# A change to a kernel

A Trainium2 kernel in raw Bass. Each change is traced through the code before it is run; then its result is given, and at the end why.

## The inputs

From the reference program:

~~~python
kernel_name = 'mk_adaln_d1_jaxref_r4_08cac4'
~~~

The reference program's inputs, by name, type and shape:

~~~text
L0_attn_X: float32 [2, 2048, 512]
L0_attn_S_n: float32 [2, 512]
L0_attn_W_Q: float32 [512, 512]
L0_attn_hh_b: float32 [512]
L0_attn_gn_weight: float32 [512]
L0_attn_gn_bias: float32 [512]
L0_ffn_lut: float32 [16]
L0_ffn_gate_idx: int32 [1376, 512]
L0_ffn_up_idx: int32 [1376, 512]
L0_ffn_down_idx: int32 [512, 1376]
L0_c: float32 [2, 512]
L0_wmod: float32 [512, 3072]
~~~

## The kernel

This version passes the check below. Parts that the changes do not touch are left out, as marked.

~~~python
from contextlib import ExitStack, contextmanager
import numpy as np
import concourse.bass as bass
from concourse import mybir
F32 = mybir.dt.float32
F16 = mybir.dt.float16
I32 = mybir.dt.int32
ALU = mybir.AluOpType
ACT = mybir.ActivationFunctionType
AX = mybir.AxisListType.X
RMAX = bass.bass_isa.ReduceOp.max
P = 128
BATCH, T, C = 2, 2048, 512
BLK = 512
A = BLK // P
K = C // P
NB = T // BLK
F = 1376
J = -(-F // P)
F_LAST = F - (J - 1) * P
GRP, GSZ = 32, 16
ROPE = 64
S = 2
G = BATCH * NB // S
LUT = 16
EPS = 1e-5
RSQRT_SEED = float(0x5F3759DF)
EXP1 = float(1 << 23)
SA, CA, GA, SB, CB, GB = range(6)
NCH = 3 * J
AHEAD = 4
SUMMED = AHEAD * NB + 6
POOL_PAIRS = 2
V, HALF, Q4 = LUT // 2, P // 2, P // 4
SPLIT = ((0, 0), (0, 1), (1, 0))
class Steps:
    def __init__(self, eng, sem):
        self.eng, self.sem, self.base, self.n = eng, sem, 0, 0
    def mark(self, ins):
        ins.then_inc(self.sem, 1)
        self.n += 1
    def wait(self):
        self.eng.wait_ge(self.sem, self.base + self.n)
    def step(self, ins):
        self.mark(ins)
        self.wait()
    @contextmanager
    def loop(self, first, end, per):
        start = self.base + self.n
        with self.eng.Fori(first, end) as i:
            self.base, self.n = start + (i - first) * per, 0
            yield i
            assert self.n == per, self.n
        self.base, self.n = start + (end - first) * per, 0
def reach(eng, sem, value):
    if not isinstance(value, int) or value > 0:
        eng.wait_ge(sem, value)
def build(nc, x, wq, hh_b, gn_w, gn_b, lut, idx, c_t, wmod, cos, sin, out):
    x2_dram = nc.dram_tensor("x2_dram", (BATCH, NB, P, A * C), F32, kind="Internal").ap()
    bias_dram = nc.dram_tensor("bias_dram", (BATCH, P, K * C), F32, kind="Internal").ap()
    x_toks = x.rearrange("b (m a p) n -> b m p a n", p=P, a=A)
    x2_rows = x2_dram.rearrange("b m p (q n) -> b m p q n", q=A)
    out_rows = out.rearrange("b (m p q) n -> b m p q n", p=P, q=A)
    with ExitStack() as ctx:
        def sb(name, shape, dt):
            return ctx.enter_context(nc.sbuf_tensor(name, shape, dt))
        def sem(name):
            return ctx.enter_context(nc.semaphore(name))
        w_all = sb("w_all", [P, 2 * NCH * BLK], F16)
        W = [w_all[:, h * NCH * BLK:(h + 1) * NCH * BLK] for h in range(2)]
        MOD_AT = (0, 8, NCH, 16, NCH + 16, NCH + 24)
        DIAG_AT = 24
        mod_w = [w_all[:, at * BLK:at * BLK + 2 * K * C].bitcast(F32).rearrange("p (k n) -> p k n", k=K)
                 for at in MOD_AT]
        diag = w_all[:, DIAG_AT * BLK:DIAG_AT * BLK + V * P].rearrange("p (v n) -> p v n", v=V)
# ... lines 76 to 78 left out
        H = work[:, 0:A * C].rearrange("p (a n) -> p a n", a=A)
        hq_all = work[:, A * C:2 * A * C].bitcast(F16)
        hq = [hq_all[:, h * K * BLK:(h + 1) * K * BLK].rearrange("p (k n) -> p k n", k=K) for h in range(2)]
        R = [sb(f"R{i}", [P, A * C], F32) for i in range(2)]
        xa = sb("xa", [P, A, C], F32)
        h32 = sb("h32", [P, 2, BLK], F32)
        sq = sb("sq", [P, 2, BLK], F32)
        WQ = [sb(f"WQ{h}", [P, K, C], F16) for h in range(2)]
        cosT = sb("cosT", [P, T // P * (ROPE // 2)], F32)
        sinT = sb("sinT", [P, T // P * (ROPE // 2)], F32)
        hhS = sb("hhS", [P, C], F32)
        gaB = sb("gaB", [P, BATCH, C], F32)
        gbB = sb("gbB", [P, BATCH, C], F32)
        sg = sb("sg", [P, S, BLK], F32)
        ident = sb("ident", [P, P], F32)
        vec = sb("vec", [P, 5, K, BATCH], F32)
        gnw = sb("gnw", [P, K], F32)
        gnb = sb("gnb", [P, K], F32)
        cT = sb("cT", [P, K, BATCH], F32)
        lutS = sb("lutS", [P, LUT], F32)
        lutH = sb("lutH", [P, 2, LUT], F32)
        lut16 = sb("lut16", [P, LUT], F16)
        lutQ = sb("lutQ", [P, 2, LUT // 2], F32)
        esel = sb("esel", [P, P // 2], F32)
        shift = sb("shift", [P, 1], F32)
# ... lines 104 to 106 left out
        ls = sb("ls", [P, 5, A], F32)
        gs = sb("gs", [P, 4, A * GRP], F32)
        col = sb("col", [P, 16], F32)
        hd = sb("hd", [P, S, BLK], F32)
        ps = ctx.enter_context(nc.psum_tensor("ps", [P, 8 * BLK], F32))
        def bank(i):
            return ps[:, i * BLK:(i + 1) * BLK]
        GU, TB, QY = (0, 1, 2, 3), (4, 5), (6, 7)
        def part(t, i):
            return t[:, i * BLK:(i + 1) * BLK]
# ... lines 117 to 119 left out
        idx16 = [hid[i][:, (LUT + 4) * BLK:(LUT + 6) * BLK].rearrange("p (h n) -> p h n", h=2) for i in range(2)]
        bias_rows = [h2[b].rearrange("p s k n -> p (s k n)").bitcast(F32) for b in range(BATCH)]
        idx_sel = [h32[:, i].bitcast(I32) for i in range(2)]
        bit = [sq[:, i].bitcast(I32) for i in range(2)]
        mask = [xa[:, i].bitcast(I32) for i in range(3)]
        pairs = [[part(work, g) for g in range(8)], [part(R[g // 4], g % 4) for g in range(8)]]
        (c_wqmax, c_wqall, c_sq, c_isq, c_s, c_is, c_sh, c_kappa, c_kappa2, c_e, c_tmp) = \
            (col[:, i:i + 1] for i in range(11))
        def idx_loaded(w, par):
            if isinstance(w, int) and w < SUMMED:
                return 16 * (w - par) + 32
            return 8 * (w - par) + 16 + 8 * SUMMED
        x_in = sem("x_in"); x_in_h = sem("x_in_h"); rows_in = [sem("rows_in0"), sem("rows_in1")]
        wq_in = sem("wq_in"); const_in = sem("const_in"); rope_in = sem("rope_in")
        mod_in = [sem(f"mod_in{s}") for s in range(6)]
        idx_in = [sem("idx_in0"), sem("idx_in1")]
        x2_out = sem("x2_out"); x2_rest = sem("x2_rest"); y_out = [sem("y_out0"), sem("y_out1")]
        id_zero = sem("id_zero"); id_ready = sem("id_ready"); wq_all = sem("wq_all")
        dstep = sem("dstep")
        silu_c = sem("silu_c"); vec_mm = sem("vec_mm"); row_mm = sem("row_mm")
        vec_ready = sem("vec_ready"); row_ready = sem("row_ready")
        wq_max = sem("wq_max"); wq_ready = sem("wq_ready")
        ln_stats = sem("ln_stats"); xn_ready = sem("xn_ready"); xt_ready = sem("xt_ready")
        h32_ready = sem("h32_ready"); hi_ready = sem("hi_ready"); lo_ready = sem("lo_ready")
        q_ready = sem("q_ready"); q_taken = sem("q_taken"); pre_tanh = sem("pre_tanh"); tanh_ready = sem("tanh_ready")
        centered = sem("centered"); squared = sem("squared"); sq_summed = sem("sq_summed")
        g_ready = sem("g_ready"); gt_ready = sem("gt_ready"); x2_ready = sem("x2_ready")
        lut_split = sem("lut_split"); esel_ready = sem("esel_ready"); diag_ready = sem("diag_ready")
        idx_used = sem("idx_used"); idx16_ready = sem("idx16_ready")
        onehot_ready = sem("onehot_ready"); w_sum = sem("w_sum")
# ... lines 150 to 156 left out
        SELECT_AFTER = [u * 7 // 4 for u in range(NCH - SUMMED)]
        LN_A = [0, 1, 2, 3, 8, 9, 10, 11]
        LN_B = [4, 5, 6, 7, 12, 13, 14, 15]
        R_A = [0, 1, 2, 3, 6, 7, 8, 9]
        R_D = [4, 5, 10, 11, 12, 13, 14, 15]
        @block.sync
        def _(sp):
            def load_x(src, m, tile=xa):
                reach(sp, xt_ready, K * m if tile is xa else 0)
                sp.dma_start(tile[:], src).then_inc(x_in if tile is xa else x_in_h, 16)
            def load_idx(w, par):
                if isinstance(w, int) and w < SUMMED:
                    reach(sp, idx16_ready, w - 1)
                    for d in range(2):
                        sp.dma_start(idx_sum[par][d * HALF:(d + 1) * HALF],
                                     idx[w].rearrange("(h p) n -> p h n", h=2)).then_inc(idx_in[par], 16)
                else:
                    reach(sp, idx_used, w - 1 - SUMMED)
                    sp.dma_start(idx_sel[par], idx[w] if isinstance(w, int) else
                                 idx[bass.ds(w, 1)].squeeze(0)).then_inc(idx_in[par], 16)
            def load_rows(r, src):
                sp.dma_start(R[r].rearrange("p (q n) -> p q n", q=A), src).then_inc(rows_in[r], 16)
            def rows_of_block(b, q):
                return x.rearrange("b (m p q) n -> b q p m n", p=P, q=A)[b, q]
            def x2_of_block(b, q):
                return x2_dram.rearrange("b m p (q n) -> b q p m n", q=A)[b, q]
            sp.dma_start(cT[:], c_t).then_inc(const_in, 16)
            sp.dma_start(lutS[:], lut.partition_broadcast(P)).then_inc(const_in, 16)
            sp.dma_start(hhS[:], hh_b.partition_broadcast(P)).then_inc(const_in, 16)
            sp.dma_start(gnw[:], gn_w).then_inc(const_in, 16)
            sp.dma_start(gnb[:], gn_b).then_inc(const_in, 16)
            wq_f32 = hid[0][:, 0:2 * K * C].bitcast(F32).rearrange("p (k n) -> p k n", k=K)
            mod_v = wmod.rearrange("(k p) (s n) -> s p k n", p=P, s=6)
            def load_mod(s):
                sp.dma_start(mod_w[s], mod_v[s]).then_inc(mod_in[s], 16)
            load_mod(SA)
            sp.dma_start(wq_f32, wq.rearrange("(k p) n -> p k n", p=P)).then_inc(wq_in, 16)
# ... lines 194 to 196 left out
            load_idx(1, 1)
            load_mod(GA)
            sp.dma_start(cosT[:], cos).then_inc(rope_in, 16)
            sp.dma_start(sinT[:], sin).then_inc(rope_in, 16)
            load_rows(0, rows_of_block(0, 0))
            for s in (SB, CB, GB):
                load_mod(s)
            for w in range(2, AHEAD):
                load_idx(w, w % 2)
            def store_bias(b):
                sp.wait_ge(bias_rows_ready, b + 1)
                sp.dma_start(bias_dram[b], bias_rows[b]).then_inc(bias_out, 16)
            for q in range(NB):
                if q == 0:
                    store_bias(0)
                if q + 1 < NB:
                    load_x(x_toks[0, q + 1], q + 1)
                    reach(sp, x2_out, 16 * q)
                    load_rows((q + 1) % 2, rows_of_block(0, q + 1))
                last = q == NB - 1
                for w in range(AHEAD * (q + 1), AHEAD * (q + 2) - last):
                    load_idx(w, w % 2)
                if last:
                    store_bias(1)
                if not last:
                    sp.wait_ge(x2_ready, K * (q + 1))
                    sp.dma_start(x2_of_block(0, q), R[q % 2].rearrange("p (q n) -> p q n", q=A)).then_inc(x2_out, 16)
                else:
                    for k in range(K):
                        sp.wait_ge(x2_ready, K * q + k + 1)
                        sp.dma_start(x2_rows[0, k][:, q], R[q % 2][:, k * C:(k + 1) * C]) \
                          .then_inc(x2_rest if k else x2_out, 16)
            sp.wait_ge(x2_out, 16 * NB)
# ... lines 230 to 242 left out
            def load_ffn_block(blk):
                load_x(x2_rows[blk // NB, blk % NB], LN_B[blk])
            def out_rows_of(g, s, first):
                blk = g * S + s
                with sp.Fori(first, first + A // 2) as q:
                    sp.wait_ge(o_ready, blk * A + q + 1)
                    sp.dma_start(out_rows[blk // NB, blk % NB, :, bass.ds(q, 1), :].squeeze(1),
                                 R[R_D[blk] % 2][:, bass.ds(q * C, C)]).then_inc(y_out[R_D[blk] % 2], 16)
            def down_io(g):
                for s in range(S):
                    out_rows_of(g, s, 0)
                    if g + 1 < G and s == 0:
                        load_ffn_block((g + 1) * S + 1)
                    if g == 0 and s == 1:
                        load_x(x_toks[1, 0], LN_A[NB])
                    if g == 1 and s == 1:
                        load_ffn_block(3 * S)
                    out_rows_of(g, s, A // 2)
            def load_down_rows(g, s):
                blk = g * S + s
                if g >= 2:
                    sp.wait_ge(y_out[R_D[blk] % 2], 16 * A * (blk // 2))
                load_rows(R_D[blk] % 2, x2_rows[blk // NB, blk % NB])
            for g in range(G):
# ... lines 267 to 269 left out
                if g == 1:
                    for q in range(NB):
# ... lines 272 to 282 left out
                        sp.dma_start(x2_of_block(1, q), R[R_A[n] % 2].rearrange("p (q n) -> p q n", q=A)) \
                          .then_inc(x2_out, 16)
                    sp.wait_ge(x2_out, 16 * BATCH * NB)
                    load_ffn_block(2 * S)
                for s in range(S):
                    load_down_rows(g, s)
                down_io(g)
            for r in range(2):
                sp.wait_ge(y_out[r], 16 * A * BATCH * NB // 2)
        @block.gpsimd
        def _(pool):
# ... lines 294 to 308 left out
            def split_lo(m, hi, lo):
                for k in range(K):
                    pool.wait_ge(hi_ready, K * m + k + 1)
                    nc.gpsimd.tensor_tensor(lo[:, k], h32[:, k % 2], hi[:, k], ALU.subtract).then_inc(lo_ready, 1)
            def some_pairs(w, par):
                pool.wait_ge(bit_ready, w - SUMMED + 1)
                pool.wait_ge(w_built, w - 1)
                for g in range(POOL_PAIRS):
                    ins = nc.gpsimd.tensor_scalar(pairs[par][g], bit[par], lutD[:, g:g + 1],
                                                  lutS[:, 2 * g:2 * g + 1], ALU.mult, ALU.add)
                ins.then_inc(pool_pairs, 1)
            def table_lo(w, par):
                pool.wait_ge(w_hi, w - SUMMED + 1)
                hi, lo = (W[h][:, bass.ds(w * BLK, BLK)] for h in range(2))
                nc.gpsimd.tensor_tensor(lo, pairs[par][0], hi, ALU.subtract).then_inc(w_built, 1)
            def add_bias_rows(n, b):
                r = R_A[n] % 2
                pool.wait_ge(rows_in[r], 16 * (R_A[n] // 2 + 1))
                pool.wait_ge(bias_out, 16 * (b + 1))
                nc.gpsimd.dma_start(R[r][:], bias_dram[b], accum_op=ALU.add).then_inc(rows_added[r], 16)
# ... lines 329 to 358 left out
        def _(act):
            def norm(m, x_=xa):
                act.wait_ge(ln_stats, m + 1)
                for a in range(A):
                    ins = nc.scalar.activation(x_[:, a], x_[:, a], ACT.Identity,
                                               bias=ls[:, 3, a:a + 1], scale=ls[:, 2, a:a + 1])
                ins.then_inc(xn_ready, 1)
            def affine(m, scale, shift, b, dest, dest_free, banks=TB, halves=(0, 1)):
                for k2 in (2 * h for h in halves):
                    for k in (k2, k2 + 1):
                        act.wait_ge(xt_ready, K * m + k + 1)
                        reach(act, lo_ready, K * m + max(k - 1, 0))
                        nc.scalar.activation(h32[:, k % 2], bank(banks[k % len(banks)]), ACT.Identity,
                                             bias=vec[:, shift, k, b:b + 1], scale=vec[:, scale, k, b:b + 1]) \
                          .then_inc(h32_ready, 1)
                    for k in (k2, k2 + 1):
                        act.wait_ge(h32_ready, K * m + k + 1)
                        if k == 0:
                            dest_free()
                        nc.scalar.activation(dest[:, k], h32[:, k % 2], ACT.Copy).then_inc(hi_ready, 1)
            def tanh(n, a):
                act.wait_ge(pre_tanh, A * n + a + 1)
                nc.scalar.activation(H[:, a], H[:, a], ACT.Tanh, scale=c_isq).then_inc(tanh_ready, 1)
            def square(n, a):
                act.wait_ge(centered, A * n + a + 1)
                reach(act, sq_summed, A * n + max(a - 1, 0))
                nc.scalar.activation(sq[:, a % 2], H[:, a], ACT.Square).then_inc(squared, 1)
            def silu(g, j, s):
                u = (g * J + j) * S + s
                act.wait_ge(gu_ready, u + 1)
                reach(act, hd_ready, u - 1)
                nc.scalar.activation(sg[:, s], bank(GU[2 * s]), ACT.Silu, scale=c_is).then_inc(silu_ready, 1)
            def silu_last(g, s):
                u = (g * J + J - 1) * S + s
                act.wait_ge(gu_ready, u + 1)
                reach(act, hd_ready, u - 1 + s)
                y = s * HALF
                nc.scalar.activation(sg[HALF:P, s], bank(GU[2 * s])[0:HALF], ACT.Silu, scale=c_is[HALF:P])
                nc.scalar.activation(sg[y + Q4:y + 2 * Q4, 0], bank(GU[1])[y:y + Q4], ACT.Silu,
                                     scale=c_is[y:y + Q4]).then_inc(silu_ready, 1)
            def hid_hi(g, j, s):
                u = (g * J + j) * S + s
                act.wait_ge(hd_ready, u + 1)
                nc.scalar.activation(hid[0][:, bass.ds((j * S + s) * BLK, BLK)], hd[:, s], ACT.Copy) \
                  .then_inc(hid_hi_ready, 1)
            def half_idx(w, par):
                reach(act, onehot_ready, w - 1)
                act.wait_ge(idx_in[par], (w - par) * 16 + 32)
                nc.scalar.activation(idx16[par], idx_sum[par], ACT.Identity, bias=shift[:]).then_inc(idx16_ready, 1)
            def summed_out(w, par):
                act.wait_ge(w_sum, w + 1)
                for half in range(2):
                    rows = slice(half * HALF, (half + 1) * HALF)
                    for h in range(2):
                        ins = nc.scalar.activation(W[h][rows, bass.ds(w * BLK, BLK)],
                                                   bank(GU[2 * par + half])[h * HALF:(h + 1) * HALF], ACT.Copy)
                ins.then_inc(w_built, 1)
            def pair_tables(w, par):
                act.wait_ge(bit_ready, w - SUMMED + 1)
                act.wait_ge(w_built, w - 1)
                for g in range(POOL_PAIRS, 8):
                    ins = nc.scalar.activation(pairs[par][g], bit[par], ACT.Identity,
                                               bias=lutS[:, 2 * g:2 * g + 1], scale=lutD[:, g:g + 1])
                ins.then_inc(pairs_ready, 1)
            act.wait_ge(const_in, 80)
            nc.scalar.activation(cT[:], cT[:], ACT.Silu).then_inc(silu_c, 1)
            def make_bias(b):
                for k in range(K):
                    ins = nc.scalar.activation(bias_rows[b][:, k * C:(k + 1) * C], gaB[:, b], ACT.Copy,
                                               scale=gnb[:, k:k + 1])
                ins.then_inc(bias_rows_ready, 1)
            act.wait_ge(lut_split, 1)
            half_idx(0, 0)
            half_idx(1, 1)
            norm(0)
            act.wait_ge(vec_ready, 1)
            affine(0, CA, SA, 0, hq[0], lambda: None)
            act.wait_ge(row_ready, 1)
            make_bias(0)
            half_idx(2, 0)
            def attn_block(q, last):
                w = AHEAD * q
                tanh(q, 0)
                half_idx(w + 3, 1)
                tanh(q, 1); square(q, 0); tanh(q, 2); square(q, 1)
                if not last:
                    norm(q + 1)
                tanh(q, 3)
                summed_out(w, 0)
                square(q, 2); square(q, 3)
                if not last:
                    half_idx(w + 4, 0)
                summed_out(w + 1, 1)
                if not last:
                    affine(q + 1, CA, SA, 0, hq[0], lambda: act.wait_ge(q_ready, A * q + A))
                    half_idx(w + 5, 1)
                else:
                    half_idx(w + 4, 0)
                summed_out(w + 2, 0)
                if last:
                    half_idx(w + 5, 1)
                summed_out(w + 3, 1)
                half_idx(w + 6, 0)
# ... lines 462 to 464 left out
            attn_block(NB - 1, True)
            act.wait_ge(bias_out, 16 * BATCH)
            w = AHEAD * NB
            half_idx(w + 3, 1)
# ... lines 469 to 471 left out
            half_idx(w + 5, 1)
            act.wait_ge(vec_ready, 2)
            summed_out(w + 2, 0)
            norm(LN_B[0])
# ... lines 476 to 493 left out
            def gate_units(g, first, end):
                with act.Fori(first, end) as j:
                    for s in range(S):
                        silu(g, j, s)
                        hid_hi(g, j, s)
            def gate_units_last(g):
                for s in range(S):
                    silu_last(g, s)
                    hid_hi(g, J - 1, s)
            for g in range(G):
                if g == 1:
# ... lines 505 to 508 left out
                    def attn_unit_silu(q, i):
                        silu(g, 2 + 2 * q + i // S, i % S)
                    def attn_unit_hi(q, i):
                        hid_hi(g, 2 + 2 * q + i // S, i % S)
                    def attn_block(q, last):
                        n, m = NB + q, LN_A[NB] + q
                        tanh(n, 0); tanh(n, 1); square(n, 0); tanh(n, 2); square(n, 1)
                        if not last:
                            norm(m + 1)
                        tanh(n, 3)
                        attn_unit_silu(q, 0)
                        square(n, 2)
                        attn_unit_silu(q, 1)
                        for h in range(2):
                            if not last:
                                affine(m + 1, CA, SA, 1, hq[0], lambda: act.wait_ge(q_ready, A * n + A), halves=(h,))
                            if h == 0:
                                square(n, 3)
                        attn_unit_hi(q, 0); attn_unit_hi(q, 1)
                        for i in range(2, 2 * S):
                            attn_unit_silu(q, i); attn_unit_hi(q, i)
# ... lines 530 to 542 left out
        def _(dve):
# ... lines 544 to 546 left out
            def alone():
                v.memset(col[:, 15:16], 0.0)
            def rsqrt(x_, t_, y_, masks_par=None):
                steps.mark(v.tensor_scalar(y_.bitcast(I32), x_.bitcast(I32), -0.5, RSQRT_SEED, ALU.mult, ALU.add))
                for i in range(9):
                    if masks_par is not None and i < V:
                        entry_mask(masks_par, i)
                    steps.wait()
                    if i % 3 == 0:
                        ins = v.tensor_tensor(t_, y_, y_, ALU.mult)
                    elif i % 3 == 1:
                        ins = v.scalar_tensor_tensor(t_, t_, -0.5, x_, ALU.mult, ALU.mult)
                    else:
                        ins = v.scalar_tensor_tensor(y_, t_, 1.5, y_, ALU.add, ALU.mult)
                    steps.mark(ins)
                steps.wait()
            def stats(m, x_=xa):
                if x_ is xa:
                    late = not isinstance(m, int) or m > LN_B[1]
                    dve.wait_ge(x_in, 16 * m + (0 if late else 16))
                else:
                    dve.wait_ge(x_in_h, 16)
                for a in range(A):
                    ins = v.bn_stats(st[:, a], x_[:, a])
                step(ins)
                alone()
                for a in range(A):
                    ins = v.bn_aggr(mv[:, a], st[:, a])
                step(ins)
                reach(dve, xn_ready, m)
                step(v.tensor_scalar(ls[:, 0], mv[:, :, 1], EPS, None, ALU.add))
                rsqrt(ls[:, 0], ls[:, 1], ls[:, 2])
                v.scalar_tensor_tensor(ls[:, 3], mv[:, :, 0], -1.0, ls[:, 2], ALU.mult, ALU.mult) \
                 .then_inc(ln_stats, 1)
            def rope_relu(n, q, a):
                reach(dve, pre_tanh, A * n + a)
                dve.wait_ge(q_ready, A * n + a + 1)
                Q = bank(QY[a % 2])
# ... lines 585 to 593 left out
                v.tensor_tensor(rot2[:, 0], rot2[:, 0], tmp2[:, 1], ALU.subtract)
                step(v.tensor_tensor(rot2[:, 1], rot2[:, 1], tmp2[:, 0], ALU.add))
                v.scalar_tensor_tensor(H[:, a, ROPE:], Q[:, ROPE:], 0.0, hhS[:, ROPE:], ALU.max, ALU.add) \
                 .then_inc(q_taken, 1)
                v.scalar_tensor_tensor(H[:, a, 0:ROPE], gs2[:, 0:ROPE], 0.0, hhS[:, 0:ROPE],
                                       ALU.max, ALU.add).then_inc(pre_tanh, 1)
            def center(n, a):
                dve.wait_ge(tanh_ready, A * n + a + 1)
                Hg = H[:, a].rearrange("p (g e) -> p g e", e=GSZ)
                sums = gs[:, 0, a * GRP:(a + 1) * GRP]
                step(v.tensor_reduce(sums, Hg, axis=AX, op=ALU.add))
                v.scalar_tensor_tensor(Hg, sums.unsqueeze(2).broadcast_to((P, GRP, GSZ)), -1.0 / GSZ, Hg,
                                       ALU.mult, ALU.add) \
                 .then_inc(centered, 1)
            def sum_squares(n, a):
                dve.wait_ge(squared, A * n + a + 1)
                v.tensor_reduce(gs[:, 1, a * GRP:(a + 1) * GRP], sq[:, a % 2].rearrange("p (g e) -> p g e", e=GSZ),
                                axis=AX, op=ALU.add).then_inc(sq_summed, 1)
            def group_scale(n, b, masks_par=None):
                dve.wait_ge(sq_summed, A * n + A)
                step(v.tensor_scalar(gs[:, 1], gs[:, 1], 1.0 / GSZ, EPS, ALU.mult, ALU.add))
                rsqrt(gs[:, 1], gs[:, 2], gs[:, 3], masks_par)
                r = gs[:, 3].rearrange("p (a g) -> p a g", a=A)
                ga = vec[:, GA, :, b].unsqueeze(2).broadcast_to((P, A, GRP))
                step(v.tensor_tensor(r, r, ga, ALU.mult))
                Hg = H.rearrange("p a (g e) -> p (a g) e", e=GSZ)
                v.tensor_tensor(Hg, Hg, gs[:, 3].unsqueeze(2).broadcast_to((P, A * GRP, GSZ)), ALU.mult) \
                 .then_inc(g_ready, 1)
            def residual(n, r):
                dve.wait_ge(rows_added[r], 16 * (n // 2 + 1))
                for k in range(K):
                    Rk = R[r][:, k * C:(k + 1) * C]
                    dve.wait_ge(gt_ready, K * n + k + 1)
                    v.scalar_tensor_tensor(Rk, bank(TB[k % 2]), gnw[:, k:k + 1], Rk, ALU.mult, ALU.add) \
                     .then_inc(x2_ready, 1)
            def masks(w, par):
                masks_free(w)
                for v_ in range(V):
                    entry_mask(par, v_)
            def masks_free(w):
                reach(dve, w_sum, w - 1)
                dve.wait_ge(idx16_ready, w + 1)
            def entry_mask(par, v_):
                ins = v.tensor_scalar(onehot[par][:, v_], idx16[par], float(v_), None, ALU.is_equal)
                if v_ == V - 1:
                    ins.then_inc(onehot_ready, 1)
            def low_bit(w, par):
                dve.wait_ge(idx_in[par], idx_loaded(w, par))
                v.tensor_scalar(bit[par], idx_sel[par], 1, None, ALU.bitwise_and).then_inc(bit_ready, 1)
            def build_chunk(w, par, more=True):
                for i in range(3):
                    ins = v.tensor_scalar(mask[i], idx_sel[par], 2 << i, None, ALU.bitwise_and)
# ... lines 646 to 658 left out
            def hidden(g, j, s):
                u = (g * J + j) * S + s
                reach(dve, hid_ready, u - 1)
                dve.wait_ge(silu_ready, u + 1)
                v.scalar_tensor_tensor(hd[:, s], bank(GU[2 * s + 1]), c_kappa, sg[:, s], ALU.mult, ALU.mult) \
                 .then_inc(hd_ready, 1)
            def hidden_last(g, s):
                u = (g * J + J - 1) * S + s
                reach(dve, hid_ready, u - 1)
                dve.wait_ge(silu_ready, u + 1)
                y = s * HALF + Q4
                v.scalar_tensor_tensor(hd[HALF:P, s], bank(GU[2 * s])[HALF:P], c_kappa[HALF:P], sg[HALF:P, s],
                                       ALU.mult, ALU.mult)
                v.scalar_tensor_tensor(hd[Q4:HALF, s], bank(GU[1])[y:y + Q4], c_kappa[y:y + Q4], sg[y:y + Q4, 0],
                                       ALU.mult, ALU.mult).then_inc(hd_ready, 1)
            def hid_lo(g, j, s):
                u = (g * J + j) * S + s
                dve.wait_ge(hid_hi_ready, u + 1)
                at = bass.ds((j * S + s) * BLK, BLK)
                v.tensor_tensor(hid[1][:, at], hd[:, s], hid[0][:, at], ALU.subtract).then_inc(hid_ready, 1)
            def down_out(g, s, q, b, par):
                d = (g * S + s) * A + q
                r = R_D[g * S + s] % 2
                dve.wait_ge(y_ready, d + 1)
                step(v.scalar_tensor_tensor(hd[:, par], bank(QY[par]), c_kappa2, gbB[:, b], ALU.mult, ALU.mult))
                Rq = R[r][:, bass.ds(q * C, C)]
                v.tensor_tensor(Rq, hd[:, par], Rq, ALU.add).then_inc(o_ready, 1)
            dve.wait_ge(const_in, 80)
            gs2 = gs[:, 2]
            def magnitude(dst, src):
                step(v.tensor_scalar(dst.bitcast(I32), src.bitcast(I32), 0x7FFFFFFF, None, ALU.bitwise_and))
            def exponent(dst, src, lowest, highest):
                step(v.tensor_scalar(dst.bitcast(I32), src.bitcast(I32), 0x7F800000, None, ALU.bitwise_and))
                step(v.tensor_scalar(dst.bitcast(I32), dst.bitcast(I32), lowest * EXP1, highest * EXP1,
                                     ALU.max, ALU.min))
            def field(dst, src, times, plus):
                step(v.tensor_scalar(dst.bitcast(I32), src.bitcast(I32), float(times), plus * EXP1,
                                     ALU.mult, ALU.add))
# ... lines 697 to 709 left out
            step(v.tensor_scalar(lut16[:], lutS[:], 1.0, None, ALU.mult))
            step(v.tensor_scalar(lutH[:, 0], lut16[:], 1.0, None, ALU.mult))
            step(v.tensor_tensor(lutH[:, 1], lutS[:], lutH[:, 0], ALU.subtract))
            for d in range(2):
                v.memset(shift[d * HALF:(d + 1) * HALF], -float(d * V))
# ... lines 715 to 722 left out
            dve.wait_ge(wq_all, 1)
            exponent(c_e, c_wqall, 60, 186)
            field(c_sq, c_e, -1, 264)
            field(c_isq, c_sq, -1, 254)
            v.tensor_scalar(hhS[:], hhS[:], c_sq, None, ALU.mult)
            step(v.tensor_scalar(wq_s, wq_f32, c_sq, None, ALU.mult))
            step(v.tensor_scalar(WQ[0].rearrange("p k n -> p (k n)"), wq_s, 1.0, None, ALU.mult))
            v.tensor_tensor(WQ[1].rearrange("p k n -> p (k n)"), wq_s, WQ[0].rearrange("p k n -> p (k n)"),
                            ALU.subtract).then_inc(wq_ready, 1)
            vps = bank(QY[1])[:, 0:5 * K * BATCH].rearrange("p (s k b) -> p s k b", s=5, k=K)
            gate_ps = bank(GU[3])[:, 0:5 * K * BATCH].rearrange("p (s k b) -> p s k b", s=5, k=K)
            def gate_of(dst, src, tmp, tmp2):
                v.tensor_scalar(tmp, src, 0.0, 2.0, ALU.is_ge, ALU.mult)
                magnitude(tmp2, src)
                step(v.tensor_scalar(tmp2, tmp2, 0.25, None, ALU.max))
                return v.scalar_tensor_tensor(dst, tmp, 1.0, tmp2, ALU.subtract, ALU.mult)
            dve.wait_ge(vec_mm, 1)
            v.tensor_copy(vec[:, SA], vps[:, SA])
            v.tensor_scalar(vec[:, CA], vps[:, CA], 1.0, None, ALU.add).then_inc(vec_ready, 1)
            dve.wait_ge(rope_in, 32)
            def gates_of_attn():
                dve.wait_ge(vec_mm, 2)
                flat = lambda t: t.rearrange("p k b -> p (k b)")
                step(gate_of(flat(vec[:, GA]), flat(gate_ps[:, GA]), gs[:, 3, 0:K * BATCH],
                             gs[:, 3, K * BATCH:2 * K * BATCH]))
                for b in range(BATCH):
                    dve.wait_ge(row_mm, b + 1)
                    step(gate_of(gaB[:, b], bank(GU[b]), hd[:, 0], hd[:, 1]))
                    ins = v.memset(col[:, 14:15], 0.0)
                ins.then_inc(row_ready, 1)
            masks(0, 0)
            gates_of_attn()
            def scales_of_ffn():
                dve.wait_ge(vec_mm, 3)
                v.tensor_copy(vec[:, SB], vps[:, SB])
                v.tensor_scalar(vec[:, CB], vps[:, CB], 1.0, None, ALU.add).then_inc(vec_ready, 1)
            def attn_block(q, half, last):
                w = AHEAD * q
                masks(w + 1, 1)
                rope_relu(q, q, 0); rope_relu(q, q, 1); center(q, 0); rope_relu(q, q, 2); center(q, 1)
                if not last:
                    stats(q + 1)
                rope_relu(q, q, 3)
                sum_squares(q, 0); center(q, 2); sum_squares(q, 1); center(q, 3)
                if not last:
                    masks(w + 2, 0)
                sum_squares(q, 2); sum_squares(q, 3)
                if last:
                    group_scale(q, 0)
                    masks(w + 2, 0)
                else:
                    masks_free(w + 3)
                    group_scale(q, 0, 1)
                    masks(w + 4, 0)
                if q == NB - 2:
                    scales_of_ffn()
                residual(q, half)
                if last:
                    masks(w + 3, 1)
                    masks(w + 4, 0)
            for q in range(NB):
                attn_block(q, q % 2, q == NB - 1)
            w = AHEAD * NB
            masks(w + 1, 1)
            masks(w + 2, 0)
            stats(LN_B[0])
            masks(w + 3, 1)
            stats(LN_B[1], H)
            masks(w + 4, 0)
            masks(w + 5, 1)
            for b in range(BATCH):
                dve.wait_ge(row_mm, BATCH + b + 1)
                step(gate_of(gbB[:, b], bank(QY[b]), hd[:, 0], hd[:, 1]))
            low_bit(SUMMED, SUMMED % 2)
            w = SUMMED
            for u in range(S * J):
                if u < S * (J - 1):
                    hidden(0, u // S, u % S)
                else:
                    hidden_last(0, u % S)
                if u in SELECT_AFTER:
                    build_chunk(w, w % 2, w + 1 < NCH)
# ... lines 805 to 809 left out
            def gate_units(g, first, end):
                with steps.loop(first, end, 0) as j:
                    for s in range(S):
                        hidden(g, j, s)
                        hid_lo(g, j, s)
            def gate_units_last(g):
                for s in range(S):
                    hidden_last(g, s)
                    hid_lo(g, J - 1, s)
# ... lines 819 to 823 left out
                    def attn_hidden(q, i):
                        hidden(g, 2 + 2 * q + i // S, i % S)
                    def attn_lo(q, i):
                        hid_lo(g, 2 + 2 * q + i // S, i % S)
                    def attn_block(q, half, last):
                        n, m = NB + q, LN_A[NB] + q
                        rope_relu(n, q, 0); rope_relu(n, q, 1); center(n, 0); rope_relu(n, q, 2); center(n, 1)
                        if not last:
                            stats(m + 1)
                        rope_relu(n, q, 3)
                        sum_squares(n, 0); center(n, 2); sum_squares(n, 1); center(n, 3)
                        attn_hidden(q, 0)
                        sum_squares(n, 2); sum_squares(n, 3)
                        attn_hidden(q, 1)
                        group_scale(n, 1)
                        attn_lo(q, 0); attn_lo(q, 1)
                        attn_hidden(q, 2); attn_lo(q, 2)
                        residual(n, half)
                        attn_hidden(q, 3); attn_lo(q, 3)
# ... lines 843 to 858 left out
        def _(pe):
            def transpose_x(m, a_blocks, x_=xa, banks=TB):
                pe.wait_ge(xn_ready, m + 1)
                for k in range(K):
                    if k == 0:
                        reach(pe, h32_ready, K * m)
                        reach(pe, x2_ready, K * a_blocks)
                    if k >= len(banks):
                        pe.wait_ge(h32_ready, K * m + k - 1)
                    for a in range(A):
                        ins = nc.tensor.transpose(bank(banks[k % len(banks)])[:, a * P:(a + 1) * P],
                                                  x_[:, a, k * P:(k + 1) * P], ident[:])
                    ins.then_inc(xt_ready, 1)
            def project(n, m, y_before):
                pe.wait_ge(lo_ready, K * (m + 1))
                reach(pe, o_ready, y_before)
                for a in range(A):
                    reach(pe, q_taken, A * n + max(a - 1, 0))
                    for k in range(K):
                        for i, (wp, hp) in enumerate(SPLIT):
                            ins = nc.tensor.matmul(bank(QY[a % 2]), hq[hp][:, k, a * P:(a + 1) * P], WQ[wp][:, k],
                                                   start=(k == 0 and i == 0), stop=(k == K - 1 and i == 2))
                    ins.then_inc(q_ready, 1)
            def transpose_g(n, m):
                pe.wait_ge(g_ready, n + 1)
                pe.wait_ge(h32_ready, K * (m + 1))
                for k in range(K):
                    if k >= 2:
                        pe.wait_ge(x2_ready, K * n + k - 1)
                    for a in range(A):
                        ins = nc.tensor.transpose(bank(TB[k % 2])[:, a * P:(a + 1) * P],
                                                  H[:, a, k * P:(k + 1) * P], ident[:])
                    ins.then_inc(gt_ready, 1)
            def sum_chunk(w, par, first=False):
                pe.wait_ge(onehot_ready, w + 1)
                reach(pe, w_built, w if first else w - 1)
                for half in range(2):
                    for v_ in range(V):
                        ins = nc.tensor.matmul(bank(GU[2 * par + half]), diag[:, v_], onehot[par][:, v_, half],
                                               start=v_ == 0, stop=v_ == V - 1)
                ins.then_inc(w_sum, 1)
            def gate_up(g, j, s):
                u = (g * J + j) * S + s
                reach(pe, hd_ready, u - 1)
                for t in range(2):
                    for k in range(K):
                        for i, (wp, hp) in enumerate(SPLIT):
                            at = (2 * j + t) * BLK + k * P
                            ins = nc.tensor.matmul(bank(GU[2 * s + t]), W[wp][:, bass.ds(at, P)], h2[hp][:, s, k],
                                                   start=(k == 0 and i == 0), stop=(k == K - 1 and i == 2))
                ins.then_inc(gu_ready, 1)
            def gate_up_last(g):
                X, Y = (2 * J - 2) * BLK, (2 * J - 1) * BLK
# ... lines 912 to 928 left out
            def down(g, s, q, par, first=False):
                d = (g * S + s) * A + q
                reach(pe, o_ready, d - 1 if g or s or par else d)
                for j in range(J):
                    if first and j == J - 1:
                        pe.wait_ge(hid_ready, (g + 1) * J * S - S + s + 1)
                    for i, (wp, hp) in enumerate(SPLIT):
                        at = (j * S + s) * BLK + q * P
                        w_at = (2 * J + j) * BLK
                        ins = nc.tensor.matmul(bank(QY[par]), hid[hp][:, bass.ds(at, P)], W[wp][:, w_at:w_at + BLK],
                                               start=(j == 0 and i == 0), stop=(j == J - 1 and i == 2))
                ins.then_inc(y_ready, 1)
            def mod_vec(sections, to=QY[1]):
                if sections[0] == SB:
                    pe.wait_ge(q_taken, A * (NB - 1))
                for s in sections:
                    pe.wait_ge(mod_in[s], 16)
                    for kb in range(K):
                        at = (s * K + kb) * BATCH
                        for k in range(K):
                            ins = nc.tensor.matmul(bank(to)[:, at:at + BATCH], mod_w[s][:, k, kb * P:(kb + 1) * P],
                                                   cT[:, k], start=k == 0, stop=k == K - 1)
                ins.then_inc(vec_mm, 1)
            def mod_row(s, banks):
                if banks is QY:
                    pe.wait_ge(q_taken, A * NB)
                pe.wait_ge(mod_in[s], 16)
                for b in range(BATCH):
                    for k in range(K):
                        ins = nc.tensor.matmul(bank(banks[b]), cT[:, k, b:b + 1].broadcast_to((P, P)),
                                               mod_w[s][:, k], start=k == 0, stop=k == K - 1)
                    ins.then_inc(row_mm, 1)
            pe.wait_ge(silu_c, 1)
            pe.wait_ge(id_ready, 1)
            mod_vec((SA, CA))
            mod_vec((GA,), GU[3])
            transpose_x(0, 0)
            mod_row(GA, GU)
            pe.wait_ge(wq_ready, 1)
            pe.wait_ge(diag_ready, 1)
            def attn_block(q, last=False, scales=False):
                w = AHEAD * q
                project(q, q, 0)
                sum_chunk(w, 0, True)
                sum_chunk(w + 1, 1)
                if last:
                    mod_row(GB, QY)
                    transpose_g(q, q)
                else:
                    transpose_x(q + 1, q)
                sum_chunk(w + 2, 0)
                if scales:
                    mod_vec((SB, CB))
                sum_chunk(w + 3, 1)
                if not last:
                    transpose_g(q, q + 1)
            pe.wait_ge(row_ready, 1)
            with pe.Fori(0, NB - 2) as q:
                attn_block(q)
            attn_block(NB - 2, scales=True)
            pe.wait_ge(vec_ready, 2)
            attn_block(NB - 1, last=True)
            w = AHEAD * NB
            for i in range(3):
                sum_chunk(w + i, i % 2)
            transpose_x(LN_B[0], NB)
# ... lines 995 to 1019 left out
                    def attn_block(q, last):
                        n, m = NB + q, LN_A[NB] + q
                        project(n, m, A * S * g)
                        gate_up(g, 2 + 2 * q, 0)
                        gate_up(g, 2 + 2 * q, 1)
                        if not last:
                            transpose_x(m + 1, n)
                        gate_up(g, 3 + 2 * q, 0)
                        gate_up(g, 3 + 2 * q, 1)
                        transpose_g(n, m if last else m + 1)
# ... lines 1030 to 1047 left out
_INS = {"x": "L0_attn_X", "wq": "L0_attn_W_Q", "hh_b": "L0_attn_hh_b", "lut": "L0_ffn_lut", "wmod": "L0_wmod"}
def chunks(gate_idx, up_idx, down_idx):
    full, half = (J - 1) * P, (J - 1) * P + HALF
    both = lambda first, end: [gate_idx[first:end], up_idx[first:end]]
    rows = [part for j in range(J - 1) for part in both(j * P, (j + 1) * P)]
    rows += both(full, half) + both(half, F) + [np.zeros((HALF, C), gate_idx.dtype)]
    gate_up = np.concatenate(rows).reshape(2 * J, P, K, P).transpose(0, 3, 2, 1).reshape(2 * J, P, BLK)
    down_t = np.ascontiguousarray(down_idx.T)
    pad = np.zeros((J * P - F, C), down_t.dtype)
    down = np.concatenate([down_t[:full], pad, down_t[half:], down_t[full:half]]).reshape(J, P, K * P)
    return np.concatenate([gate_up, down])
def rope_tables():
    e = (np.arange(0, ROPE, 2, dtype=np.float32) / np.float32(ROPE)).astype(np.float64)
    inv_freq = (1 / (np.float64(10000) ** e).astype(np.float32)).astype(np.float32)
    angle = np.arange(T, dtype=np.float32)[:, None] * inv_freq[None, :]
    lay = lambda a: np.ascontiguousarray(
        a.astype(np.float32).reshape(T // P, P, ROPE // 2).transpose(1, 0, 2).reshape(P, -1))
    return lay(np.cos(angle.astype(np.float64))), lay(np.sin(angle.astype(np.float64)))
def kernel(**inputs):
# ... lines 1067 to 1075 left out
    aps = {k: nc.dram_tensor(f"{k}_dram", v.shape, mybir.dt.from_np(v.dtype), kind="ExternalInput").ap()
           for k, v in a.items()}
    out = nc.dram_tensor("out_dram", (BATCH, T, C), F32, kind="ExternalOutput").ap()
# ... lines 1079 to 1082 left out
~~~

## The check

Each version is built for the chip and then run in the instruction-level simulator with its race detector on. The run must end, and the outputs must be finite and agree with the reference within bounds. A version can fail by a data race, a semaphore race, a deadlock, NaN or inf, wrong values, a read of memory that it has not written, or a refusal by the build. The simulator fills memory that was never written with NaN and refuses most reads of bytes that still belong to an earlier tile.

## Change 1, to the kernel above

~~~diff
--- before.py
+++ after.py
@@ -58,6 +58,7 @@
 def build(nc, x, wq, hh_b, gn_w, gn_b, lut, idx, c_t, wmod, cos, sin, out):
     x2_dram = nc.dram_tensor("x2_dram", (BATCH, NB, P, A * C), F32, kind="Internal").ap()
     bias_dram = nc.dram_tensor("bias_dram", (BATCH, P, K * C), F32, kind="Internal").ap()
+    gate_dram = nc.dram_tensor("gate_dram", (2, BATCH, K, P), F32, kind="Internal").ap()
     x_toks = x.rearrange("b (m a p) n -> b m p a n", p=P, a=A)
     x2_rows = x2_dram.rearrange("b m p (q n) -> b m p q n", q=A)
     out_rows = out.rearrange("b (m p q) n -> b m p q n", p=P, q=A)
@@ -91,7 +92,7 @@
         gbB = sb("gbB", [P, BATCH, C], F32)
         sg = sb("sg", [P, S, BLK], F32)
         ident = sb("ident", [P, P], F32)
-        vec = sb("vec", [P, 5, K, BATCH], F32)
+        vec = sb("vec", [P, 6, K, BATCH], F32)
         gnw = sb("gnw", [P, K], F32)
         gnb = sb("gnb", [P, K], F32)
         cT = sb("cT", [P, K, BATCH], F32)
@@ -136,8 +137,9 @@
         x2_out = sem("x2_out"); x2_rest = sem("x2_rest"); y_out = [sem("y_out0"), sem("y_out1")]
         id_zero = sem("id_zero"); id_ready = sem("id_ready"); wq_all = sem("wq_all")
         dstep = sem("dstep")
-        silu_c = sem("silu_c"); vec_mm = sem("vec_mm"); row_mm = sem("row_mm")
-        vec_ready = sem("vec_ready"); row_ready = sem("row_ready")
+        silu_c = sem("silu_c"); vec_mm = sem("vec_mm")
+        vec_ready = sem("vec_ready"); gates_ready = sem("gates_ready")
+        gates_out = sem("gates_out"); row_in = [sem("row_in0"), sem("row_in1")]
         wq_max = sem("wq_max"); wq_ready = sem("wq_ready")
         ln_stats = sem("ln_stats"); xn_ready = sem("xn_ready"); xt_ready = sem("xt_ready")
         h32_ready = sem("h32_ready"); hi_ready = sem("hi_ready"); lo_ready = sem("lo_ready")
@@ -206,9 +208,21 @@
             def store_bias(b):
                 sp.wait_ge(bias_rows_ready, b + 1)
                 sp.dma_start(bias_dram[b], bias_rows[b]).then_inc(bias_out, 16)
+            def store_gates(i, s):
+                sp.wait_ge(gates_ready, i + 1)
+                sp.dma_start(gate_dram[i].rearrange("b k p -> p k b"), vec[:, s]).then_inc(gates_out, 16)
+            def load_gate_rows(i, tile):
+                sp.wait_ge(gates_out, 16 * (i + 1))
+                sp.dma_start(tile.rearrange("p b n -> p (b n)"),
+                             gate_dram[i].rearrange("b k p -> (b k p)").partition_broadcast(P)) \
+                  .then_inc(row_in[i], 16)
+            store_gates(0, GA)
+            load_gate_rows(0, gaB)
             for q in range(NB):
                 if q == 0:
                     store_bias(0)
+                if q == NB - 1:
+                    store_gates(1, GB)
                 if q + 1 < NB:
                     load_x(x_toks[0, q + 1], q + 1)
                     reach(sp, x2_out, 16 * q)
@@ -217,6 +231,7 @@
                 for w in range(AHEAD * (q + 1), AHEAD * (q + 2) - last):
                     load_idx(w, w % 2)
                 if last:
+                    load_gate_rows(1, gbB)
                     store_bias(1)
                 if not last:
                     sp.wait_ge(x2_ready, K * (q + 1))
@@ -433,7 +448,7 @@
             norm(0)
             act.wait_ge(vec_ready, 1)
             affine(0, CA, SA, 0, hq[0], lambda: None)
-            act.wait_ge(row_ready, 1)
+            act.wait_ge(row_in[0], 16)
             make_bias(0)
             half_idx(2, 0)
             def attn_block(q, last):
@@ -613,6 +628,7 @@
                 dve.wait_ge(sq_summed, A * n + A)
                 step(v.tensor_scalar(gs[:, 1], gs[:, 1], 1.0 / GSZ, EPS, ALU.mult, ALU.add))
                 rsqrt(gs[:, 1], gs[:, 2], gs[:, 3], masks_par)
+                dve.wait_ge(gates_ready, 1)
                 r = gs[:, 3].rearrange("p (a g) -> p a g", a=A)
                 ga = vec[:, GA, :, b].unsqueeze(2).broadcast_to((P, A, GRP))
                 step(v.tensor_tensor(r, r, ga, ALU.mult))
@@ -729,7 +745,7 @@
             step(v.tensor_scalar(WQ[0].rearrange("p k n -> p (k n)"), wq_s, 1.0, None, ALU.mult))
             v.tensor_tensor(WQ[1].rearrange("p k n -> p (k n)"), wq_s, WQ[0].rearrange("p k n -> p (k n)"),
                             ALU.subtract).then_inc(wq_ready, 1)
-            vps = bank(QY[1])[:, 0:5 * K * BATCH].rearrange("p (s k b) -> p s k b", s=5, k=K)
+            vps = bank(QY[1])[:, 0:6 * K * BATCH].rearrange("p (s k b) -> p s k b", s=6, k=K)
             gate_ps = bank(GU[3])[:, 0:5 * K * BATCH].rearrange("p (s k b) -> p s k b", s=5, k=K)
             def gate_of(dst, src, tmp, tmp2):
                 v.tensor_scalar(tmp, src, 0.0, 2.0, ALU.is_ge, ALU.mult)
@@ -740,20 +756,18 @@
             v.tensor_copy(vec[:, SA], vps[:, SA])
             v.tensor_scalar(vec[:, CA], vps[:, CA], 1.0, None, ALU.add).then_inc(vec_ready, 1)
             dve.wait_ge(rope_in, 32)
+            def gate_columns(s, from_ps):
+                flat = lambda t: t.rearrange("p k b -> p (k b)")
+                n = K * BATCH
+                gate_of(flat(vec[:, s]), flat(from_ps[:, s]), hd[:, 0, 0:n], hd[:, 0, n:2 * n]).then_inc(gates_ready, 1)
             def gates_of_attn():
                 dve.wait_ge(vec_mm, 2)
-                flat = lambda t: t.rearrange("p k b -> p (k b)")
-                step(gate_of(flat(vec[:, GA]), flat(gate_ps[:, GA]), gs[:, 3, 0:K * BATCH],
-                             gs[:, 3, K * BATCH:2 * K * BATCH]))
-                for b in range(BATCH):
-                    dve.wait_ge(row_mm, b + 1)
-                    step(gate_of(gaB[:, b], bank(GU[b]), hd[:, 0], hd[:, 1]))
-                    ins = v.memset(col[:, 14:15], 0.0)
-                ins.then_inc(row_ready, 1)
+                gate_columns(GA, gate_ps)
             masks(0, 0)
             gates_of_attn()
             def scales_of_ffn():
                 dve.wait_ge(vec_mm, 3)
+                gate_columns(GB, vps)
                 v.tensor_copy(vec[:, SB], vps[:, SB])
                 v.tensor_scalar(vec[:, CB], vps[:, CB], 1.0, None, ALU.add).then_inc(vec_ready, 1)
             def attn_block(q, half, last):
@@ -790,9 +804,7 @@
             stats(LN_B[1], H)
             masks(w + 4, 0)
             masks(w + 5, 1)
-            for b in range(BATCH):
-                dve.wait_ge(row_mm, BATCH + b + 1)
-                step(gate_of(gbB[:, b], bank(QY[b]), hd[:, 0], hd[:, 1]))
+            dve.wait_ge(row_in[1], 16)
             low_bit(SUMMED, SUMMED % 2)
             w = SUMMED
             for u in range(S * J):
@@ -949,21 +961,11 @@
                             ins = nc.tensor.matmul(bank(to)[:, at:at + BATCH], mod_w[s][:, k, kb * P:(kb + 1) * P],
                                                    cT[:, k], start=k == 0, stop=k == K - 1)
                 ins.then_inc(vec_mm, 1)
-            def mod_row(s, banks):
-                if banks is QY:
-                    pe.wait_ge(q_taken, A * NB)
-                pe.wait_ge(mod_in[s], 16)
-                for b in range(BATCH):
-                    for k in range(K):
-                        ins = nc.tensor.matmul(bank(banks[b]), cT[:, k, b:b + 1].broadcast_to((P, P)),
-                                               mod_w[s][:, k], start=k == 0, stop=k == K - 1)
-                    ins.then_inc(row_mm, 1)
             pe.wait_ge(silu_c, 1)
             pe.wait_ge(id_ready, 1)
             mod_vec((SA, CA))
             mod_vec((GA,), GU[3])
             transpose_x(0, 0)
-            mod_row(GA, GU)
             pe.wait_ge(wq_ready, 1)
             pe.wait_ge(diag_ready, 1)
             def attn_block(q, last=False, scales=False):
@@ -972,17 +974,16 @@
                 sum_chunk(w, 0, True)
                 sum_chunk(w + 1, 1)
                 if last:
-                    mod_row(GB, QY)
                     transpose_g(q, q)
                 else:
                     transpose_x(q + 1, q)
                 sum_chunk(w + 2, 0)
                 if scales:
-                    mod_vec((SB, CB))
+                    mod_vec((SB, CB, GB))
                 sum_chunk(w + 3, 1)
                 if not last:
                     transpose_g(q, q + 1)
-            pe.wait_ge(row_ready, 1)
+            pe.wait_ge(gates_ready, 1)
             with pe.Fori(0, NB - 2) as q:
                 attn_block(q)
             attn_block(NB - 2, scales=True)
~~~

### Trace

1. The diff, hunk by hunk.
 - `gate_dram`: internal DRAM, (2, BATCH, K, P) F32.
 - `vec`: from 5 sections to 6, 32 bytes more per partition.
 - Semaphores: `row_mm` and `row_ready` go; `gates_ready`, `gates_out` and `row_in[2]` come.
 - SP: `store_gates` and `load_gate_rows`, for GA before the q loop and for GB at q = NB-1.
 - ACT: `make_bias(0)` waits on `row_in[0]`.
 - DVE: `group_scale` waits `gates_ready` 1; `vps` has 6 sections; `gate_columns` replaces the row gates, with scratch in `hd`; `scales_of_ffn` adds GB; a `row_in[1]` wait replaces the gbB gates.
 - PE: `mod_row` goes (banks GU 0, 1 and QY 6, 7); `mod_vec` takes GB; the wait before the Fori is on `gates_ready`.

2. Layout of the round trip. `mod_vec` with kb puts channel kb*128+p on partition p, at column `(s*K + kb)*BATCH + b`. `vps` viewed "p (s k b)" agrees. The largest column is (5*4+3)*2+1 = 47, inside 48 and inside the bank. The store is `gate_dram[i].rearrange("b k p -> p k b")` from `vec[:, s]`; both sides are [128, 4, 2]. The load flattens "(b k p)", so row position b*512 + k*128 + p lands at `gaB[:, b, k*128+p]`. That is the channel order of the removed row matmul, whose rhs was `mod_w[s][:, k]` over n. The gate function acts elementwise and is the same, so the values agree.

3. Operand legality. The store's SBUF side takes partitions from dim 0 and then steps inside the row. Its DRAM side has a last step of 512 elements, so it lowers to one descriptor per element, as the Trainium skill's DMA page says of strided last dims. That makes 1024 data descriptors of 4 bytes, about 64 per engine with k = 16, far below 65,535. Slow, but legal on the chip. Whether the builder wants an explicit permission for such a pattern is not printed. The load's source uses `partition_broadcast` like `hh_b`, and `R[r].rearrange` shows that a tensor handle accepts `rearrange`.

4. Who writes `vec[:, GA]` before the store reads it? The last op of `gate_of` writes dst and increments `gates_ready`. SP waits `gates_ready` 1. For GB the second increment gives 2, and SP waits 2. Only DVE increments, in order, so neither wait can be met by a different increment. DRAM read after write: the load waits `gates_out` 16, then 32; the second store is issued only after SP has passed 16, so no two stores share the count. The page asks for the full completion count, and it is waited for.

5. Hazards within `gate_columns`. `tmp` is `hd[:, 0, 0:8]`, `tmp2` is `hd[:, 0, 8:16]`. The write of `tmp` is unmarked, but `magnitude` and the max that follow are both stepped before the final op reads it, so a later DVE op's completion has been waited on. Both reads of PSUM happen before the final op, the second within a stepped instruction. Could another engine hold `hd` here? Its printed readers are `hid_hi`, `hid_lo` and `down_out`, all in the feed-forward part. None is live at q = 2.

6. PSUM bank GU[3] at the start. PE writes it in `mod_vec((GA,), GU[3])`, and DVE reads it after `vec_mm` 2. `sum_chunk(1, 1)` rewrites GU[2] and GU[3]. PE first passes `pe.wait_ge(gates_ready, 1)`, which follows both DVE reads. GU[0] and GU[1] lose a writer and a reader together.

7. Read of `vec[:, GA]` by DVE. The old code stepped it. Now `group_scale` has `dve.wait_ge(gates_ready, 1)` before `step(v.tensor_tensor(r, r, ga, ALU.mult))`. That wait covers the read, and it stays true at value 2.

8. GB in `mod_vec((SB, CB, GB))`, at q = NB-2 = 2. PE waits `q_taken` 12, so all four Q tiles of n = 0, 1, 2 have been taken from QY. `mod_in[5]` reaches 16 from a load issued before the q loop. Is `mod_w[GB]` intact? MOD_AT[5] = 33+24 = 57, so it covers blocks 57..64, W[1] chunks 24..31. `summed_out` writes only w < 22. Chunks 24 and up come through `build_chunk` and `table_lo`, and DVE enters that part after its `vec_mm` 3 wait. GA's bytes (blocks 33..40) are rewritten by `summed_out(0..7)` after `w_sum`, behind PE's GA matmuls in order. Repeated `start` in one bank clears bits, not data, and each group ends before the next begins; finished columns survive.

9. QY[1] after that. `project(3)` writes it at a = 1. PE has `pe.wait_ge(vec_ready, 2)` before the last block; that increment is on the CB op, which follows `gate_columns(GB, vps)` and the SB copy on DVE. No conflict.

10. The removed `mod_row(GB, QY)` carried `q_taken` 16. Does anything rely on it? QY's last read in batch 0's attention is in `rope_relu(3, 3, 3)`. Afterwards PE runs `transpose_g(3, 3)`, which waits `g_ready` 4. That comes from DVE after `pre_tanh`, `tanh_ready`, `center` and `sum_squares` of tile 3, so the read is over before any later PE write to QY. The old reader of `bank(QY[b])` in DVE has gone too, with its `row_mm` waits.

11. Can SP stall for ever? GA: SP waits `gates_ready` 1 after issuing x, rope, mod and idx 0..3. The idx 2 and 3 loads need `idx16_ready` 1 and 2, from ACT's first two `half_idx` calls, which run before it needs any gate row. DVE needs `rope_in`, `idx16_ready` 1 and `vec_mm` 2, all from transfers already issued. ACT then waits `row_in[0]`, and only afterwards must SP see `bias_rows_ready` 1. No cycle.

12. GB: before q = 3, SP at q = 2 has waited `x2_ready` 12. Those increments come from `residual(2)`, which DVE runs after `scales_of_ffn`. So `gates_ready` is already 2 when `store_gates(1, GB)` arrives. `load_gate_rows(1, gbB)` comes before `store_bias(1)` and depends only on its own store. DVE's `row_in[1]` wait sits after the last `masks`, so it cannot hold up what SP needs. A middle trip, q = 1, adds no SP wait at all.

13. Readers of the rows. `make_bias(0)` follows `act.wait_ge(row_in[0], 16)`; the later call for b = 1, in lines not printed, comes after it on ACT, and both halves of `gaB` land in one DMA. `gbB` is read by `down_out` on DVE, after `row_in[1]` 16. Writes to `vec[:, SB]` and `vec[:, CB]` touch other bytes than the DMA's sections. Whether an unprinted line still names `row_ready` cannot be told; the printed uses are all replaced.

14. Weighing. No printed line gives a fault. The riskiest new access is the DRAM round trip of the gates: `sp.wait_ge(gates_out, 16 * (i + 1))` closes it on the DRAM side and the `row_in` waits close it on the readers. The remaining doubt is the builder's attitude to the 4-byte strided store. The forecast is a pass.

Verdict before the run: it passes the check (chance of passing: 77 in 100).

### Result

The version was refused by the build.

~~~text
ValueError: Your last dimension for gate_dram ap.ap=[[1, 128], [128, 4], [512, 2]] isn't contiguous! This results in O(n) DMAs for 1 element each. Fix or silence with `dma_start(..., allow_slow_non_contiguous=True)` or `with nc.allow_non_contiguous_dma(reason=...)`, which add [1, 1] padding
  line 1080, in kernel: build(nc, **aps, out=out)
  line 164, in build: @block.sync
  line 219, in _: store_gates(0, GA)
  line 213, in store_gates: sp.dma_start(gate_dram[i].rearrange("b k p -> p k b"), vec[:, s]).then_inc(gates_out, 16)
~~~

## Trying a fix

Step 3 saw the stride but left the builder's answer open. In `store_gates(0, GA)`, the shape (BATCH, K, P) turned to "p k b" gives steps 1, 128 and 512 with counts 128, 4 and 2. The last dimension thus steps 512 elements, and `dma_start` refuses it. The change's `gate_dram` layout and this store set it off; GB shares them.

The store needs contiguous runs, and so does the load: keeping "(b k p)" in the load over a (P, K, BATCH) tensor would only move the slip. DRAM and both row tiles therefore keep the order p, k, b. The permutation moves into the SBUF reads of `make_bias` and `down_out`, where a later dimension may step within a partition. The message's permission flag would silence this check and add [1, 1] padding; it would leave the last dimension strided.

~~~diff
--- before.py
+++ after.py
@@ -59,5 +59,5 @@
     x2_dram = nc.dram_tensor("x2_dram", (BATCH, NB, P, A * C), F32, kind="Internal").ap()
     bias_dram = nc.dram_tensor("bias_dram", (BATCH, P, K * C), F32, kind="Internal").ap()
-    gate_dram = nc.dram_tensor("gate_dram", (2, BATCH, K, P), F32, kind="Internal").ap()
+    gate_dram = nc.dram_tensor("gate_dram", (2, P, K, BATCH), F32, kind="Internal").ap()
     x_toks = x.rearrange("b (m a p) n -> b m p a n", p=P, a=A)
     x2_rows = x2_dram.rearrange("b m p (q n) -> b m p q n", q=A)
@@ -89,6 +89,6 @@
         sinT = sb("sinT", [P, T // P * (ROPE // 2)], F32)
         hhS = sb("hhS", [P, C], F32)
-        gaB = sb("gaB", [P, BATCH, C], F32)
-        gbB = sb("gbB", [P, BATCH, C], F32)
+        gaB = sb("gaB", [P, P, K, BATCH], F32)
+        gbB = sb("gbB", [P, P, K, BATCH], F32)
         sg = sb("sg", [P, S, BLK], F32)
         ident = sb("ident", [P, P], F32)
@@ -211,9 +211,9 @@
             def store_gates(i, s):
                 sp.wait_ge(gates_ready, i + 1)
-                sp.dma_start(gate_dram[i].rearrange("b k p -> p k b"), vec[:, s]).then_inc(gates_out, 16)
+                sp.dma_start(gate_dram[i], vec[:, s]).then_inc(gates_out, 16)
             def load_gate_rows(i, tile):
                 sp.wait_ge(gates_out, 16 * (i + 1))
-                sp.dma_start(tile.rearrange("p b n -> p (b n)"),
-                             gate_dram[i].rearrange("b k p -> (b k p)").partition_broadcast(P)) \
+                sp.dma_start(tile.rearrange("p n k b -> p (n k b)"),
+                             gate_dram[i].rearrange("n k b -> (n k b)").partition_broadcast(P)) \
                   .then_inc(row_in[i], 16)
             store_gates(0, GA)
@@ -440,5 +440,6 @@
             def make_bias(b):
                 for k in range(K):
-                    ins = nc.scalar.activation(bias_rows[b][:, k * C:(k + 1) * C], gaB[:, b], ACT.Copy,
+                    ins = nc.scalar.activation(bias_rows[b][:, k * C:(k + 1) * C].rearrange("p (j n) -> p j n", j=K),
+                                               gaB[:, :, :, b].rearrange("p n j -> p j n"), ACT.Copy,
                                                scale=gnb[:, k:k + 1])
                 ins.then_inc(bias_rows_ready, 1)
@@ -697,5 +698,7 @@
                 r = R_D[g * S + s] % 2
                 dve.wait_ge(y_ready, d + 1)
-                step(v.scalar_tensor_tensor(hd[:, par], bank(QY[par]), c_kappa2, gbB[:, b], ALU.mult, ALU.mult))
+                step(v.scalar_tensor_tensor(hd[:, par].rearrange("p (k n) -> p k n", k=K),
+                                            bank(QY[par]).rearrange("p (k n) -> p k n", k=K), c_kappa2,
+                                            gbB[:, :, :, b].rearrange("p n k -> p k n"), ALU.mult, ALU.mult))
                 Rq = R[r][:, bass.ds(q * C, C)]
                 v.tensor_tensor(Rq, hd[:, par], Rq, ALU.add).then_inc(o_ready, 1)
~~~

The store now writes 8 contiguous floats per partition, and the load reads 1024 contiguous floats into each partition. Channel k*128+n stays at (n, k, b), which both readers select, so values should hold. Each row tile keeps its 4096 bytes per partition, and no wait changes. The risks are a left-out reader of `gaB` or `gbB` in the old shape and an ordering fault hidden by the refusal; both seem less likely than a pass. Chance of passing: 80 in 100.

The patched version passed the check.

The run confirms that the patched store and load build, and that the two readers pick the right channels; the patched version was not run on a chip. The patch cures the fault for the check: both DMAs now end in a dimension of step 1, with no permission and no added wait. It gives up channel order in `gaB` and `gbB`, whose readers now step 8 floats. Transposing the columns through `ident` before the store might be another place; it was not tried.

## Why change 1 failed

The rule that decides the case comes from the build: in a raw Bass kernel such as this one, a DMA whose last dimension is not contiguous is refused unless the call or its context permits it. The Trainium skill's DMA page, in its rules for kernel authors, gives the cost behind this, one descriptor per element.

Before the change no gate went through DRAM: `mod_row` had the matmul write each gate row across the free dimension on all partitions, so no transposing view was needed.

On a chip. The build refuses this version, so no program exists and nothing reaches a chip.

The trace in hindsight. Step 3 holds, but it stopped short. It worked out the stride and the 1024 descriptors rightly, called the store "Slow, but legal on the chip", left the builder's answer open and moved on. Step 14 carried the same doubt into a forecast of a pass at 77. Its sentence "No printed line gives a fault" is false: the `sp.dma_start` line of `store_gates` is printed, and the build refuses it.

The forecast leaned on a slow pattern being an accepted one. The printed diff showed a transposing view with no permission argument on `dma_start`. The other printed rearranged DMA views end in a dimension of step 1, such as `idx[w].rearrange("(h p) n -> p h n", h=2)` and `x_toks`, so nothing printed showed a strided last dimension getting through.

Since the build stopped at this store, the ordering claims of steps 4 to 13 were not run in the failing version. The patched version leaves every wait as it was and passed, so the check found no race and no deadlock in that ordering.

To carry over. When a change adds or alters a DMA, write out both sides' step and count lists; in raw Bass, if the last dimension is not contiguous, this builder refuses the DMA unless the call or its context carries the explicit permission.
